# A change to a kernel

A Trainium2 kernel in raw Bass. Each change is traced through the code before it is run; then its result is given, and at the end why.

## The inputs

From the reference program:

~~~python
kernel_name = 'mk_adaln_ffn_d4_seqx_r8_fb1cd3'
~~~

The reference program's inputs, by name, type and shape:

~~~text
x: float32 [4, 256, 256]
fside_BxSxS_0: float32 [4, 256, 256]
cond_512: float32 [4, 64]
L0_cond_w: float32 [256]
L0_cond_u: float32 [256]
L0_ffn_w_gate: float32 [1024, 256]
L0_ffn_w_up: float32 [1024, 256]
L0_ffn_w_down: float32 [256, 1024]
L1_cond_w: float32 [256]
L1_cond_u: float32 [256]
L1_ffn_rw1: float32 [256, 128]
L1_ffn_rw2: float32 [128, 8]
L1_ffn_w1: float32 [8, 256, 1024]
L1_ffn_b1: float32 [8, 1024]
L1_ffn_w2: float32 [8, 1024, 256]
L1_ffn_b2: float32 [8, 256]
L2_cond_w: float32 [256]
L2_cond_u: float32 [256]
L2_ffn_wq_gate: int32 [704, 256]
L2_ffn_s_gate: float32 [704]
L2_ffn_wq_up: int32 [704, 256]
L2_ffn_s_up: float32 [704]
L2_ffn_wq_down: int32 [256, 704]
L2_ffn_s_down: float32 [256]
L3_cond_w: float32 [256]
L3_cond_u: float32 [256]
L3_ffn_ln_w: float32 [256]
L3_ffn_ln_b: float32 [256]
L3_ffn_W1: float32 [1024, 256]
L3_ffn_b1: float32 [1024]
L3_ffn_W2: float32 [256, 1024]
L3_ffn_b2: float32 [256]
~~~

## The kernel

This version passes the check below. Parts that the changes do not touch are left out, as marked.

~~~python
from contextlib import ExitStack
import concourse.bass as bass
from concourse import mybir
P = 128
ALU = mybir.AluOpType
ACT = mybir.ActivationFunctionType
F32 = mybir.dt.float32
F32R = mybir.dt.float32r
BF16 = mybir.dt.bfloat16
I32 = mybir.dt.int32
I16 = mybir.dt.int16
U32 = mybir.dt.uint32
AX = mybir.AxisListType
MAGIC = 1.5 * 2.0 ** 23
def bass_adaln_ffn_stack(nc: bass.Bass, A, out: bass.AP):
    B, S, C = A["x_bsc"].shape[0], 256, 256
    NT = B * S
    T = NT // P
    KC = C // P
# ... lines 20 to 22 left out
    E = A["moe_w1"].shape[0]
# ... lines 24 to 29 left out
    NB = C // 32
    RING = 3
    TILES = (2 * NT + E) // P + E
    with ExitStack() as ctx:
        def sb(name, shape, dt=F32):
            return ctx.enter_context(nc.sbuf_tensor(name, shape, dt))
        def sem(name):
            return ctx.enter_context(nc.semaphore(name))
        x = sb("x", [P, T, C])
        with nc.sbuf_tensor("y2r", [P, 2, 2, KC, 256], F32R) as y2r:
            pass
        v = sb("v", [P, KC, NT])
        with nc.sbuf_tensor("qgu", [P, 2, KC, HQ], F32R) as qgu:
            pass
        ek = sb("ek", [P, KC, NT])
        ekv = sb("ekv", [P, KC, NT])
        g = sb("g", [P, 2, KC, NT])
        y1 = sb("y1", [P, T, C])
        scr = sb("scr", [P, 7360])
        nf, nb, df, db, gv = (scr[:, i * NT:(i + 1) * NT] for i in range(5))
        decay = scr[:, 5 * NT:6 * NT + 1]
        template = scr[:, 6 * NT + 8:7 * NT + 9]
        ratio = sb("ratio", [P, 2, KC, NT])
        yT = sb("yT", [P, KC, NT])
# ... lines 54 to 59 left out
        identf = sb("identf", [P, P])
        identb = sb("identb", [P, P], BF16)
        pick = sb("pick", [P, P], BF16)
        onesf = sb("onesf", [P, P])
# ... lines 64 to 81 left out
        decay0 = [decay, big[:, 9216:9216 + NT + 1], decay, decay]
        silu0 = big[:, 15360:16384].rearrange("p (b n) -> p b n", b=2)
        W2_AT = KC * HI
        EW = W2_AT + IC * C
        hT = [yT[:, k].rearrange("p (c t) -> p c t", c=IC) for k in range(2)]
        W1_AT = RING * EW + NT
# ... lines 88 to 90 left out
        gcT = big[0:2 * E, RING * EW:RING * EW + NT]
        yr = [y1[:], g[:, 0].rearrange("p k (a c) -> p (k a) c", c=C)]
        qgu_i = scr[:, 0:3072].bitcast(I32).rearrange("p (m k h) -> p m k h", m=2, k=KC)
# ... lines 94 to 96 left out
        brf = scr[:, 5120:6400]
        lnb = scr[:, 6400:6656]
        br = scr[:, 6656:7296].bitcast(BF16)
        G = T // 2
# ... lines 101 to 127 left out
        wscale = small[:, 62:65]
        rw1 = sb("rw1", [P, KC, P])
        rw2 = sb("rw2", [P, E])
        cb = sb("cb", [2 * E, C])
        xg = sb("xg", [P, 3, C])
        ygT = sb("ygT", [P, 2, KC, P])
        nident = ygT[:, 0, 0]
        yo = sb("yo", [P, 2, C])
        squares0 = [xg[:, j // 2].bitcast(BF16)[:, (j % 2) * C:(j % 2 + 1) * C] for j in range(6)] + \
                   [yo[:, 0].bitcast(BF16)[:, j * C:(j + 1) * C] for j in range(2)]
# ... lines 138 to 144 stand in the diff
        mask = small[:, 320:448].rearrange("p (t k e) -> p t k e", t=T, k=2)
        nmask = small[:, 448:576].rearrange("p (t k e) -> p t k e", t=T, k=2)
        top = small[:, 576:592].rearrange("p (k t) -> p k t", k=2)
        idx = small[:, 592:608].rearrange("p (k t) -> p k t", k=2)
        act_e = small[:, 608:624].rearrange("p (k e) -> p k e", k=2)
        iota_e = small[:, 624:632]
        iota99 = small[:, 632:640]
        rmax = small[:, 640:648]
        rsum = small[:, 648:656]
        gc = small[:, 656:784].rearrange("p (t m e) -> p t m e", t=T, m=2)
        tmp64 = small[:, 784:848].rearrange("p (t e) -> p t e", t=T)
# ... lines 156 to 162 stand in the diff
        slot_of = sb("slot_of", [P, 3, 2 * T])
        in_slot = yT[:, 0].bitcast(BF16).rearrange("p (n q) -> p n q", n=2 * T)
        in_tile = yT[:, 1, 0:T * TILES].bitcast(BF16).rearrange("p (n j) -> p n j", n=2 * T)
# ... lines 166 to 171 stand in the diff
        tbase = small[:, 88:96]
        iota_t = sb("iota_t", [P, TILES])
        tcmp = sb("tcmp", [P, TILES, E])
        ex3 = small[:, 864:1120].rearrange("p (k n) -> p k n", k=4)
# ... lines 176 to 191 stand in the diff
            stat_sq stat_max stat_tok pow_ready scale_ready q_magic q_tr qT_ready gu_ready
            silu_ready z_ready sq2 amax2 rms2_in rms2_pow scale2 q2_magic q2_tr q2T_ready
            down_ready x_l0 sig1 yT_ready rh_ready rh_gelu logits lg_shift lg_exp masks_ready             gate_ready gcT_tr gcT_ready ps1_ready ps2_ready bias_ready l1_done             w3q w3t w3_copy l2_int xt2_tr sig2 y2_ready y2h_ready y2T_ready gu2_ready silu2_ready h2_ready down2 x_l2             r3_tr r3_copy sig3 y3_ready var3 pow3 hq3 hq3_tr hq3T u3_ready a3_ready g3_ready q3_ready
            q3_tr q3T_ready d3_ready ob_ready x_done stored w3_copy2 r3_copy2 bias_added br_ready b1_ready ld_b1 b1_turned b1s_ready w1_ready y1_stored a_ready b_ready rows_ps rows_ready ek_free zero_row""".split()
# ... lines 196 to 202 stand in the diff
            turns += [(p, c) for c in range(HC2)]
            if p == 0:
                turns += ["x1", "x2"]
            elif p + 2 < G:
                turns += [f"x{p + 2}"]
        bias_banks = (3, 4, 5, 7)
        def bank_of(turn):
            return ps[turns.index(turn) % 3]
        def freed(turn):
            n = turns.index(turn) - 3
# ... lines 213 to 216 left out
        def tile_cols(i):
            return slice(i * P, (i + 1) * P)
        def down_bank(i):
            return ps[4][:, 0:C] if i == T - 1 else ps[2][:, (i % 2) * C:(i % 2 + 1) * C]
# ... lines 221 to 224 left out
        def transpose_w3(pe, te):
            pe.wait_ge(s["w3q"], 2)
            for b in range(4):
                bank = ps[b][:].bitcast(BF16)
                for j in range(8):
                    if b < 2:
                        src = w3q[:, 0, j * C + b * P:j * C + (b + 1) * P]
# ... lines 232 to 237 left out
        def _(sp):
            sp.dma_start(cond[:], A["cond"].unsqueeze(0).to_broadcast([P, B, A["cond"].shape[1]])).then_inc(s["ld_small"], 16)
            sp.dma_start(wu[:], A["wu_cols"]).then_inc(s["ld_small"], 16)
            kT = A["kT"].rearrange("(k p) t -> p k t", p=P)
            sp.dma_start(v[:, 0], kT[:, 0]).then_inc(s["ld_v"], 16)
            sp.dma_start(v[:, 1], kT[:, 1]).then_inc(s["ld_v1"], 16)
            for m, n in enumerate(("gateT", "upT")):
                sp.dma_start(wgu[:, m], A[n].rearrange("(k p) h -> p k h", p=P)).then_inc(s["ld_wgu"], 16)
            sp.dma_start(wd, A["downT"].rearrange("(c p) n -> p c n", p=P)).then_inc(s["ld_wd"], 16)
            sp.dma_start(x[:], A["x_bsc"].rearrange("b (s p) c -> p (b s) c", p=P)).then_inc(s["ld_x"], 16)
            sp.dma_start(rw1[:], A["rw1"].rearrange("(k p) n -> p k n", p=P)).then_inc(s["ld_router"], 16)
            sp.dma_start(rw2[:], A["rw2"]).then_inc(s["ld_router"], 16)
            sp.dma_start(cb[E:2 * E, :], A["moe_b2"]).then_inc(s["ld_b2"], 16)
            sp.dma_start(sgu, A["s_gu"]).then_inc(s["ld_sgu"], 16)
            sp.wait_ge(s["zeroed"], 1)
            sp.dma_start(Y1[0:1, :], zeros[0:1, :]).then_inc(s["zero_row"], 16)
            sp.wait_ge(s["x_l0"], T)
            sp.dma_start(b1r, A["moe_b1"]).then_inc(s["ld_b1"], 16)
            for e in range(E):
                if e == RING:
                    sp.wait_ge(s["table_ready"], 1)
                if e >= RING:
                    last = sp.value_load(table[0:1, 2 * TILES + e - RING:2 * TILES + e - RING + 1], min_val=1, max_val=TILES)
                    sp.wait_ge(s["ps2_ready"], last)
                at = (e % RING) * EW
                sp.dma_start(big[:, at:at + W2_AT].rearrange("p (k i) -> p k i", k=KC),
                             A["moe_w1"][e].rearrange("(k p) i -> p k i", p=P)).then_inc(s["ld_w"], 16)
# ... lines 265 to 270 stand in the diff
                sp.dma_start(out_v[:, i], x[:, i]).then_inc(s["stored"], 16)
            sp.wait_ge(s["stored"], 16 * T)
        @block.gpsimd
        def _(pool):
            gp = nc.gpsimd
            steps = [0]
            def link(ins):
                steps[0] += 1
                ins.then_inc(s["pool_step"], 1)
                pool.wait_ge(s["pool_step"], steps[0])
            gp.memset(zeros[:], 0.0).then_inc(s["zeroed"], 1)
            gp.memset(tri[:], 1.0)
            gp.memset(reset, 1.0)
            gp.memset(identf[:], 0.0)
            gp.memset(nident, 0.0)
            gp.memset(onesf[:], 1.0)
            gp.memset(magic[:, 0:1], MAGIC)
            gp.memset(magic[:, 1:2], -MAGIC)
            gp.memset(pexp, -0.5)
            for w in (decay0[0], decay0[1], template):
                gp.memset(w[:, 0:NT + 1:S], 0.0)
            link(gp.iota(cand[:, 0, :].bitcast(I32), pattern=[[1, E]], base=0, channel_multiplier=0))
            gp.tensor_copy(iota_e, cand[:, 0, :].bitcast(I32))
            link(gp.iota(crow_i[:].bitcast(I32), pattern=[[0, 1]], base=0, channel_multiplier=1))
            gp.tensor_copy(iota_p[:, 0:1], crow_i[:].bitcast(I32))
            link(gp.iota(rowi[:, 0:1].bitcast(I32), pattern=[[0, 1]], base=1, channel_multiplier=1))
# ... lines 297 to 303 stand in the diff
            gp.affine_select(out=tri[:], in_=tri[:], compare_op=ALU.is_gt, fill=0.0, base=0,
                             pattern=[[1, P]], channel_multiplier=-1)
            gp.memset(reset.rearrange("p (e t) -> p e t", t=T)[:, :, 0:1], 0.0).then_inc(s["iota_done"], 1)
            link(gp.affine_select(out=identf[:], in_=identf[:], compare_op=ALU.not_equal, fill=1.0, base=0,
                                  pattern=[[-1, P]], channel_multiplier=1))
            gp.affine_select(out=nident, in_=nident, compare_op=ALU.not_equal, fill=-1.0, base=0,
                             pattern=[[-1, P]], channel_multiplier=1)
            gp.tensor_copy(identb[:], identf[:]).then_inc(s["consts"], 1)
            def power(i, src_sem, n, dst, src, dst_sem):
                pool.wait_ge(src_sem, n)
                gp.tensor_tensor(dst, src, pexp[:, 0:dst.shape[1]], ALU.pow).then_inc(dst_sem, 1)
            power(0, s["stat_tok"], 1, r_, ss, s["pow_ready"])
            for q in range(T // 2):
                power(q, s["rms2_in"], q + 1, r_[:, 2 * q:2 * q + 2], ss[:, 2 * q:2 * q + 2], s["rms2_pow"])
            for b in range(T // 2):
                pool.wait_ge(s["y1_ready"], b + 1)
                gp.dma_start(Y1[1 + 2 * b * P:1 + (2 * b + 2) * P, :].rearrange("(t p) c -> p t c", p=P),
                             y1[:, 2 * b:2 * b + 2]).then_inc(s["y1_stored"], 16)
# ... lines 322 to 356 stand in the diff
        def _(act):
            sc = nc.scalar
            steps = [0]
            def link(ins):
                steps[0] += 1
                ins.then_inc(s["act_step"], 1)
                act.wait_ge(s["act_step"], steps[0])
            act.wait_ge(s["ld_small"], 32)
            link(sc.activation(ew[:], wu[:, 0], ACT.Exp))
            link(sc.activation(ew[:], ew[:], ACT.Exp, scale=-1.0))
# ... lines 367 to 486 left out
            for h in range(2):
                for k in range(KC):
                    act.wait_ge(s["y1_tr"], 2 * h + k + 1)
# ... lines 490 to 500 left out
            def copy_w1(j):
                at = act.value_load(table[0:1, j:j + 1], min_val=0, max_val=(RING - 1) * EW)
                landed = act.value_load(table[0:1, TILES + j:TILES + j + 1], min_val=32, max_val=32 * E)
                act.wait_ge(s["ld_w"], landed)
                if j >= 3:
                    act.wait_ge(s["ps1_ready"], 2 * (j - 3) + 2)
                elif j == 2:
                    act.wait_ge(s["y1_stored"], 16 * (T // 2))
                sc.activation(w1c[j % 3], big[:, bass.ds(at, W2_AT)], ACT.Copy).then_inc(s["w1_ready"], 1)
            act.wait_ge(s["table_ready"], 1)
# ... lines 511 to 513 left out
            def copy_xT(j):
                act.wait_ge(s["xt_ready"], j + 1)
                if j >= 2:
                    act.wait_ge(s["ps1_ready"], 2 * (j - 1))
                sc.activation(ygT[:, j % 2].rearrange("p k t -> p (k t)"), ps[0][:, 0:C], ACT.Copy).then_inc(s["xt_copy"], 1)
            def gelu_tile(j):
                if j >= 2:
                    act.wait_ge(s["ps2_ready"], j - 1)
                for c in range(IC):
                    if c % 4 == 0:
                        act.wait_ge(s["ps1_ready"], 2 * j + c // 4 + 1)
                    ins = sc.activation(hT[j % 2][:, c], ps[1 + 2 * (j % 2) + c // 4][:, (c % 4) * P:(c % 4 + 1) * P], ACT.Gelu,
                                        bias=b1s[:, c, j:j + 1])
                    if c % 4 == 3:
                        ins.then_inc(s["h1_ready"], 1)
            def store_yo(j):
                act.wait_ge(s["ps2_ready"], j + 1)
# ... lines 531 to 538 stand in the diff
            copy_w1(1)
            def load_w3():
                act.wait_ge(s["ek_free"], 1)
                act.dma_start(w3nat[0].rearrange("p (c k) -> p c k", c=HC3),
                              A["w3a"].rearrange("(p c) k -> p c k", c=HC3)).then_inc(s["ld_w3"], 16)
                act.dma_start(w3nat[1].rearrange("p (c k) -> p c k", c=KC),
                              A["w3b"].rearrange("(c p) k -> p c k", p=P)).then_inc(s["ld_w3"], 16)
            def load_l2():
                for m, n in enumerate(("q_gateT", "q_upT")):
                    act.dma_start(qgu_i[:, m], A[n].rearrange("(k p) h -> p k h", p=P)).then_inc(s["ld_l2"], 16)
                act.dma_start(qd.bitcast(I32), A["q_downT"].rearrange("(c p) n -> p c n", p=P)).then_inc(s["ld_l2"], 16)
            def load_rows():
                act.wait_ge(s["ratio_ready"], 4)
                for dst, n in ((sdrow, "s_down"), (lnw, "ln_w"), (lnb, "ln_b"), (brf[:, 0:H3], "b3a"), (brf[:, H3:H3 + C], "b3b")):
                    act.dma_start(dst, A[n].unsqueeze(0).to_broadcast([P, A[n].shape[0]])).then_inc(s["ld_l3rows"], 16)
            for j in range(TILES):
                if j == 15:
                    load_w3()
                elif j == 17:
                    load_rows()
                elif j == 18:
# ... lines 560 to 619 left out
            def copy_ob(i):
# ... lines 621 to 623 left out
                sc.activation(ob[i % 2], ps[7][:, 0:C], ACT.Copy).then_inc(s["ob_ready"], 1)
            act.wait_ge(s["ld_sgu"], 16)
# ... lines 626 to 628 left out
            for p in range(G + 2):
                if 1 <= p <= G:
                    sigmoid_l3(p - 1)
                if p >= 1 and p + 1 < G:
# ... lines 633 to 635 left out
                if p < G:
# ... lines 637 to 639 left out
                if p < G:
# ... lines 641 to 643 left out
                if p >= 1 and p + 1 < G:
                    head_y2(p + 1)
                if p < G:
# ... lines 647 to 651 left out
                if 1 <= p <= G:
# ... lines 653 to 657 left out
                if 1 <= p <= G:
# ... lines 659 to 661 left out
        def _(dve):
            ve = nc.vector
            steps = [0]
            def link(ins):
                steps[0] += 1
                ins.then_inc(s["dve_step"], 1)
                dve.wait_ge(s["dve_step"], steps[0])
# ... lines 669 to 671 left out
            dve.wait_ge(s["ld_small"], 32)
            link(ve.tensor_reduce(tf[:, 0], cond[:], AX.X, ALU.add))
            ve.tensor_scalar(tf[:, 0], tf[:, 0], -1.0, 80.0, ALU.mult, ALU.min).then_inc(s["tf_sum"], 1)
            dve.wait_ge(s["ld_v"], 16)
# ... lines 676 to 686 left out
            def sweep(n, of_den, back=None):
# ... lines 688 to 699 left out
                if not back:
                    ve.tensor_tensor_scan(fwd, decay0[n][:, 0:NT], src, 0.0, ALU.mult, ALU.add).then_inc(s["swept"], 1)
                if back is not False:
                    ve.tensor_tensor_scan(bwd[:, ::-1], decay0[n][:, NT:0:-1], src[:, ::-1], 0.0,
# ... lines 704 to 718 left out
            def newton(n):
# ... lines 720 to 722 left out
                link(ve.scalar_tensor_tensor(d, d, 2.0, r0[n], ALU.subtract, ALU.mult))
            def y0_of(n):
                d = dc[n]
                dve.wait_ge(s["num_ps"], n + 1)
                for h in range(2):
                    c = slice(h * 512, (h + 1) * 512)
# ... lines 729 to 734 left out
            def rt1_of(n, b, src):
                c = slice((n % KC) * P, (n % KC + 1) * P)
                return ve.scalar_tensor_tensor(rt1[:, 2 * b:2 * b + 2, c], dc[n % 2][:, b * 256:(b + 1) * 256].rearrange("p (t c) -> p t c", t=2),
                                               tf[:, 0, b:b + 1], src.rearrange("p (t c) -> p t c", t=2), ALU.mult, ALU.mult)
            def late_ratio(n):
# ... lines 740 to 742 left out
                ve.tensor_tensor_scan(df, decay[:, 0:NT], ek[:, k], 0.0, ALU.mult, ALU.add)
                ve.tensor_tensor_scan(db[:, ::-1], decay[:, NT:0:-1], ek[:, k, ::-1], 0.0, ALU.mult, ALU.add)
                ve.tensor_tensor_scan(num, decay[:, 0:NT], ekv[:, k], 0.0, ALU.mult, ALU.add)
                ve.tensor_tensor_scan(nb[:, ::-1], decay[:, NT:0:-1], ekv[:, k, ::-1], 0.0, ALU.mult, ALU.add)
                dve.wait_ge(s["euk_ready"], n + 1)
                link(ve.tensor_tensor(gk, gk, ek[:, k], ALU.subtract))
# ... lines 749 to 759 left out
                for b in range(B):
                    c = slice(b * S, (b + 1) * S)
                    ins = ve.scalar_tensor_tensor(num[:, c], df[:, c], tf[:, 3, b:b + 1], num[:, c], ALU.mult, ALU.mult)
                ins.then_inc(s["ratio_ready"], 1)
                dve.wait_ge(s["ratio_ready"], n - 3)
# ... lines 765 to 771 left out
            link(ve.tensor_scalar(wmean, ps[7][:, 0:3], 1.0 / (C * H0), 1e-5, ALU.mult, ALU.max))
# ... lines 773 to 785 left out
            for h in range(2):
                ve.tensor_reduce(amax[:, 4 * h:4 * h + 4], y0t[:, 4 * h:4 * h + 4], AX.X, ALU.max,
# ... lines 788 to 791 left out
            ve.tensor_scalar(ss, ss, 1.0 / C, 1e-6, ALU.mult, ALU.add).then_inc(s["stat_tok"], 1)
# ... lines 793 to 801 left out
            int8_scale(slice(0, T), 1)
# ... lines 803 to 805 left out
            def q0T_of(q):
                dve.wait_ge(s["q_tr"], q + 1)
                ve.tensor_scalar(q0T[:, :, q * 256:(q + 1) * 256],
                                 ps[4 + (q + 2) % 4][:].rearrange("p (k t) -> p k t", k=KC), MAGIC, None,
                                 ALU.subtract).then_inc(s["qT_ready"], 1)
# ... lines 811 to 818 left out
            def amax_z(i):
                dve.wait_ge(s["z_ready"], 2 * i + 2)
                ve.tensor_reduce(amax[:, i:i + 1], z[:, i % 4], AX.X, ALU.max,
# ... lines 822 to 836 left out
            link(ve.scalar_tensor_tensor(dc[0], dc[0], 2.0, r0[2], ALU.subtract, ALU.mult))
            dve.wait_ge(s["ld_x"], 16)
            for p in range(T // 2):
                a, b = 2 * p, 2 * p + 1
                c = slice(a, a + 2)
# ... lines 842 to 855 left out
                elif p == 2:
# ... lines 857 to 861 left out
                elif p <= 2:
# ... lines 863 to 869 left out
                elif p == 1:
# ... lines 871 to 878 left out
            for b in range(T // 2):
# ... lines 880 to 882 left out
                elif b == 2:
# ... lines 884 to 886 left out
                ve.tensor_tensor(yb, yb, rt1[:, 2 * b:2 * b + 2], ALU.mult).then_inc(s["y1_ready"], 1)
# ... lines 888 to 893 left out
            link(ve.tensor_reduce(rmax, l_ps, AX.X, ALU.max))
            ve.tensor_tensor(lg, l_ps, rmax.unsqueeze(2).to_broadcast([P, T, E]), ALU.subtract).then_inc(s["lg_shift"], 1)
            dve.wait_ge(s["lg_exp"], 1)
            link(ve.tensor_reduce(rsum, pr, AX.X, ALU.add))
# ... lines 898 to 901 left out
            for k in range(2):
                link(ve.tensor_reduce(top[:, k], pr, AX.X, ALU.max))
                link(ve.tensor_tensor(cand, pr, top[:, k].unsqueeze(2).to_broadcast([P, T, E]), ALU.is_equal))
                link(ve.scalar_tensor_tensor(cand, cand, -99.0, io_99, ALU.mult, ALU.add))
                link(ve.tensor_reduce(idx[:, k], cand, AX.X, ALU.min))
# ... lines 907 to 911 left out
            dve.wait_ge(s["cum_ready"], 1)
            cum_ps, tot_ps = ps[3][:, 0:T * E], ps[3][:, T * E:2 * T * E]
            link(ve.tensor_tensor_scan(incl, reset, tot_ps, 0.0, ALU.mult, ALU.add))
            link(ve.tensor_tensor(offs, incl, tot_ps, ALU.subtract))
            link(ve.tensor_tensor(offs, offs, cum_ps, ALU.add))
            link(ve.tensor_scalar(nti, incl.rearrange("p (e t) -> p e t", t=T)[:, :, T - 1], 1.0 / P, 0.5 + 1.0 / 512, ALU.mult, ALU.add))
            link(ve.tensor_scalar(nti, nti, MAGIC, MAGIC, ALU.add, ALU.subtract))
            link(ve.tensor_tensor_scan(tend, onesf[:, 0:E], nti, 0.0, ALU.mult, ALU.add))
            link(ve.tensor_tensor(tbase, tend, nti, ALU.subtract))
            link(ve.tensor_scalar(tbase, tbase, float(P), None, ALU.mult))
            link(ve.scalar_tensor_tensor(slot, offs, 1.0, tbase.unsqueeze(2).to_broadcast([P, E, T]), ALU.add, ALU.add))
# ... lines 923 to 929 stand in the diff
            ve.scalar_tensor_tensor(slot_of[:, 1], slot_of[:, 0], -float(P), flat, ALU.mult, ALU.add)
            link(ve.tensor_tensor(in_tile, iota_t[:].unsqueeze(1).to_broadcast([P, 2 * T, TILES]),
                                  slot_of[:, 0].unsqueeze(2).to_broadcast([P, 2 * T, TILES]), ALU.is_equal))
            ve.tensor_tensor(holds[:, :, 0], in_tile, iota_i[:].rearrange("p k t -> p (k t)").unsqueeze(2).to_broadcast([P, 2 * T, TILES]), ALU.mult)
            ve.tensor_scalar(holds[:, :, 1], in_tile, iota_p[:, 1:2], None, ALU.mult).then_inc(s["b_ready"], 1)
            for k in range(2):
                c = slice(k * T, (k + 1) * T)
                ve.tensor_tensor(in_slot[:, c], iota_r[:].unsqueeze(1).to_broadcast([P, T, P]),
                                 slot_of[:, 1, c].unsqueeze(2).to_broadcast([P, T, P]), ALU.is_equal).then_inc(s["a_ready"], 1)
            link(ve.tensor_tensor(tcmp[:], iota_t[:].unsqueeze(2).to_broadcast([P, TILES, E]),
                                  tend.unsqueeze(1).to_broadcast([P, TILES, E]), ALU.is_ge))
            link(ve.tensor_reduce(te_[:, 0], tcmp[:], AX.X, ALU.add))
            link(ve.tensor_scalar(te_[:, 0], te_[:, 0], float(E - 1), None, ALU.min))
            link(ve.tensor_scalar(te_[:, 1], te_[:, 0], float(RING), -float(RING), ALU.is_ge, ALU.mult))
            link(ve.tensor_scalar(te_[:, 2], te_[:, 0], 2.0 * RING, -float(RING), ALU.is_ge, ALU.mult))
            link(ve.tensor_tensor(te_[:, 1], te_[:, 1], te_[:, 2], ALU.add))
            link(ve.tensor_tensor(te_[:, 1], te_[:, 1], te_[:, 0], ALU.add))
            ve.tensor_scalar(table[:, 0:TILES], te_[:, 1], float(EW), None, ALU.mult)
            ve.tensor_scalar(table[:, TILES:2 * TILES], te_[:, 0], 32.0, 32.0, ALU.mult, ALU.add)
            ve.tensor_scalar(of_tile[:], te_[:, 0], iota_p[:, 0:1], None, ALU.is_equal)
            ve.tensor_copy(table[:, 2 * TILES:], tend).then_inc(s["table_ready"], 1)
# ... lines 951 to 960 stand in the diff
            link(ve.tensor_tensor(gate, gate, tmp64, ALU.add))
            link(ve.tensor_reduce(act_e, ps[7][:, 0:2 * T * E].rearrange("p (t k e) -> p k e t", t=T, k=2), AX.X, ALU.add))
            link(ve.tensor_scalar(act_e, act_e, 1.0, None, ALU.min))
            for k in range(2):
                link(ve.tensor_tensor(nmask[:, :, k], nmask[:, :, k], act_e[:, k].unsqueeze(1).to_broadcast([P, T, E]), ALU.mult))
                link(ve.tensor_tensor(nmask[:, :, k], nmask[:, :, k], top[:, k].unsqueeze(2).to_broadcast([P, T, E]), ALU.mult))
            link(ve.tensor_tensor(coef, nmask[:, :, 0], nmask[:, :, 1], ALU.add))
            ve.tensor_tensor(gate, gate, coef, ALU.add).then_inc(s["gate_ready"], 1)
            def block_scales(n=64, ex3=ex3):
                link(ve.tensor_scalar(ex3[:, 0, 0:n].bitcast(I32), ex3[:, 0, 0:n].bitcast(I32), 0x7F800000, None, ALU.bitwise_and))
# ... lines 971 to 975 left out
            dve.wait_ge(s["ld_w3"], 32)
            for m in range(2):
                w3v = w3nat[m].rearrange("p (n j) -> p n j", j=32)
                half = ex_w[m][:, 1].unsqueeze(2).to_broadcast([P, 64, 32])
                link(ve.tensor_reduce(ex_w[m][:, 0], w3v, AX.X, ALU.max, apply_absolute_value=True))
# ... lines 981 to 983 left out
                ve.tensor_tensor(w3q[:, m].rearrange("p (n j) -> p n j", j=32), w3v, half, ALU.subtract).then_inc(s["w3q"], 1)
            dve.wait_ge(s["ld_l2"], 48)
            dve.wait_ge(s["w3q"], 2)
            ve.tensor_scalar(qgu[:], qgu_i, 128.0, None, ALU.subtract)
            dve.wait_ge(s["ld_l3rows"], 16 * 5)
            ve.scalar_tensor_tensor(qd, qd.bitcast(I32), 128.0, sdrow.unsqueeze(1).to_broadcast([P, HC2, C]),
                                    ALU.subtract, ALU.mult).then_inc(s["l2_int"], 1)
            for b in range(2):
                dve.wait_ge(s["w3t"], b + 1)
                ve.tensor_copy(w3T[:, 0, b * 1024:(b + 1) * 1024], ps[b][:].bitcast(BF16)).then_inc(s["w3_copy"], 1)
            for b in range(2):
                dve.wait_ge(s["r3_tr"], b + 1)
                ve.tensor_copy(r3t[:, 2 * b:2 * b + 2].rearrange("p t c -> p (t c)"), ps[4 + b][:]).then_inc(s["r3_copy"], 1)
            dve.wait_ge(s["br_ready"], 1)
            ve.tensor_copy(b1t.rearrange("p (r i) -> p r i", r=HC3),
                           br[:, 0:H3].rearrange("p (i r) -> p r i", r=HC3)).then_inc(s["b1_ready"], 1)
            def pair(w, p):
                return w[:, 2 * p:2 * p + 2].rearrange("p t c -> p (t c)")
            def combine(p):
# ... lines 1003 to 1009 stand in the diff
            def scale_y2(p):
                dve.wait_ge(s["sig2"], p + 1)
                c = slice(256 * p, 256 * (p + 1))
                ve.tensor_tensor(yT[:, :, c], yT[:, :, c], ratio[:, 0, :, c], ALU.mult).then_inc(s["y2_ready"], 1)
            def rest_y2(p):
                dve.wait_ge(s["y2h_ready"], p + 1)
                c = slice(256 * p, 256 * (p + 1))
                if p >= 2:
                    dve.wait_ge(s["gu2_ready"], HC2 * (p - 1))
                ve.tensor_tensor(y2r[:, p % 2, 1], yT[:, :, c], y2r[:, p % 2, 0].bitcast(F32), ALU.subtract).then_inc(s["y2T_ready"], 1)
# ... lines 1020 to 1043 left out
            def norm_apply(p):
                for t in range(2):
                    ins = ve.scalar_tensor_tensor(xh[:, t], res[:, 2 * p + t], mv3[:, 2 * p + t, 0:1], lnw, ALU.subtract, ALU.mult)
# ... lines 1047 to 1051 left out
            def norm_scales(p):
                hb3 = hb.rearrange("p t (n j) -> p (t n) j", j=32)
                link(ve.tensor_reduce(ex3[:, 0, 0:16], hb3, AX.X, ALU.max, apply_absolute_value=True))
                link(block_scales(16))
            def norm_quant(p):
# ... lines 1057 to 1062 left out
                ve.tensor_tensor(hq[p % 2].rearrange("p t (n j) -> p (t n) j", j=32), xh3,
                                 ex3[:, 1, 0:16].unsqueeze(2).to_broadcast([P, 16, 32]), ALU.subtract).then_inc(s["hq3"], 1)
# ... lines 1065 to 1068 left out
            def gelu_scales(i):
                dve.wait_ge(s["g3_ready"], i + 1)
                top3 = ex3[:, 0, 0:32]
                link(ve.tensor_reduce(top3, gl3[i % 2].rearrange("p (r n q) -> p n r q", r=HC3, q=4), AX.XY, ALU.max, apply_absolute_value=True))
                link(ve.tensor_scalar(top3.bitcast(I32), top3.bitcast(I32), 0x7F800000, None, ALU.bitwise_and))
                link(ve.tensor_scalar(top3, top3, 2.0 ** -120, None, ALU.max))
                bits = top3.bitcast(I32).unsqueeze(2).to_broadcast(by_block)
                ve.tensor_scalar(inverse.bitcast(I16).rearrange("p (n q) -> p n q", q=4), bits, -1.0 / 65536, 260.0 * 128, ALU.mult, ALU.add)
                link(ve.tensor_scalar(unit.bitcast(I16).rearrange("p (n q) -> p n q", q=4), bits, 1.0 / 65536, -6.0 * 128, ALU.mult, ALU.add))
            def gelu_quant(i):
# ... lines 1079 to 1082 left out
                link(ve.tensor_scalar(t, t, MAGIC, MAGIC, ALU.add, ALU.subtract))
# ... lines 1084 to 1094 left out
            dve.wait_ge(s["ld_sgu"], 16)
# ... lines 1096 to 1098 left out
            for p in range(G + 2):
                if 1 <= p <= G:
                    add_l2(p - 1)
                if 3 <= p <= G:
                    finish_tile(2 * p - 5)
                if 1 <= p <= G:
                    norm_stats(p - 1)
                if p >= 1 and p + 1 < G:
                    scale_y2(p + 1)
                if p < G:
# ... lines 1109 to 1111 left out
                if 1 <= p <= G:
                    norm_apply(p - 1)
                if p < G:
                    gate_l2(p, 1)
                if 1 <= p <= G:
                    norm_scales(p - 1)
                if p < G:
                    gate_l2(p, 2)
                if p >= 1 and p + 1 < G:
                    rest_y2(p + 1)
                if 1 <= p <= G:
                    norm_quant(p - 1)
                if p < G:
                    gate_l2(p, 3)
                if 2 <= p <= G:
# ... lines 1127 to 1129 left out
                if p < G:
# ... lines 1131 to 1134 left out
                if 1 <= p <= G:
# ... lines 1136 to 1140 left out
                if p + 2 < G:
# ... lines 1142 to 1145 left out
        def _(pe):
            te = nc.tensor
            def add_up(bank, n, part, of_den, tiles):
# ... lines 1149 to 1151 left out
                if part == 0:
                    pe.wait_ge(s["ek_ready" if of_den else "ekv_ready"], k + 1)
                elif part == 1:
                    pe.wait_ge(s["euk_ready" if of_den else "gv0_ready"], n + 1)
                else:
                    pe.wait_ge(s["swept"], 4 * n + (part - 1) + (0 if of_den else 2))
                src, unit = ((minus, nident), (plus, identf[:]), (fwd, identf[:]), (bwd, identf[:]))[part]
                for i in tiles:
                    at = i - tiles[0]
                    ins = te.matmul(ps[bank + at // 4][:, (at % 4) * P:(at % 4 + 1) * P], src[:, tile_cols(i)], unit,
                                    start=(part == 0 and at % 4 == 0), stop=(part == 3 and at % 4 == 3))
                if part == 3:
                    ins.then_inc(s["den_ps" if of_den else "num_ps"], 1)
            def add_all(bank, n, of_den, tiles=tuple(range(T))):
                for part in range(4):
                    add_up(bank, n, part, of_den, tiles)
# ... lines 1168 to 1171 left out
            te.matmul(ps[7][:, 0:3], onesf[:], wsum, start=True, stop=True).then_inc(s["wabs_sum"], 1)
# ... lines 1173 to 1178 left out
            for part in range(3):
                add_up(2, 2, part, False, tuple(range(T)))
# ... lines 1181 to 1190 left out
            def turn_y0(q):
                for i in (2 * q, 2 * q + 1):
                    pe.wait_ge(s["q_magic"], i + 1)
                    for k in range(KC):
                        ins = te.transpose(ps[4 + (q + 2) % 4][:, k * 256 + (i % 2) * P:k * 256 + (i % 2 + 1) * P],
                                           y0t[:, i, k * P:(k + 1) * P], identf[:])
                ins.then_inc(s["q_tr"], 1)
            def turn(i):
                pe.wait_ge(s["q2_magic"], i + 1)
                for h in range(2):
                    if i >= 1:
                        pe.wait_ge(s["q2T_ready"], 2 * i - 1 + h)
                    for c in range(4):
                        ins = te.transpose(ps[h][:, c * P:(c + 1) * P], z[:, i % 4, (4 * h + c) * P:(4 * h + c + 1) * P], identf[:])
# ... lines 1205 to 1225 left out
            for p in range(1, T // 2):
# ... lines 1227 to 1233 left out
                elif p == 2:
# ... lines 1235 to 1258 left out
            def ratio_to_tokens(l, bank, dst_sem):
                for i in range(T):
                    for k in range(KC):
                        ins = te.transpose(ps[bank + i // 2][:, (i % 2) * C + k * P:(i % 2) * C + (k + 1) * P],
                                           ratio[:, l % 2, k, tile_cols(i)], identf[:])
# ... lines 1264 to 1266 left out
            for h in range(2):
                pe.wait_ge(s["y1_ready"], 2 * h + 2)
                for k in range(KC):
                    for i in range(4):
                        ins = te.transpose(ps[4 + 2 * h + k][:, i * P:(i + 1) * P], y1[:, 4 * h + i, k * P:(k + 1) * P], identf[:])
                    ins.then_inc(s["y1_tr"], 1)
# ... lines 1273 to 1283 left out
            te.matmul(ps[3][:, T * E:2 * T * E], onesf[:], msum, start=True, stop=True)
            te.matmul(ps[7][:, 0:2 * T * E], onesf[:], small[:, 320:448], start=True, stop=True).then_inc(s["cum_ready"], 1)
# ... lines 1286 to 1291 left out
            def turn_gates(h):
# ... lines 1293 to 1295 left out
                else:
                    pe.wait_ge(s["rows_ready"], 1)
                for i in range(4):
                    ins = te.transpose(ps[6][0:2 * E, i * P:(i + 1) * P], gc[:, 4 * h + i].rearrange("p m e -> p (m e)"), identf[:])
                ins.then_inc(s["gcT_tr"], 1)
            def x_transpose(j):
                pe.wait_ge(ld_xg[j % 3], 16 * (j // 3 + 1))
                if j >= 1:
                    pe.wait_ge(s["xt_copy"], j)
                for k in range(KC):
                    ins = te.transpose(ps[0][:, k * P:(k + 1) * P], xg[:, j % 3, k * P:(k + 1) * P], identf[:])
                ins.then_inc(s["xt_ready"], 1)
            def down_tile(j, at):
                pe.wait_ge(s["h1_ready"], 2 * j + 2)
                if j >= 2:
                    pe.wait_ge(s["yo_ready"], j - 1)
                for c in range(IC):
                    ins = te.matmul(ps[5 + 2 * (j % 2)][:, 0:C], hT[j % 2][:, c], big[:, bass.ds(at + (W2_AT + c * C), C)],
                                    start=(c == 0), stop=(c == IC - 1))
                ins.then_inc(s["ps2_ready"], 1)
            pe.wait_ge(s["table_ready"], 1)
# ... lines 1317 to 1322 left out
            for j in range(TILES):
                at = pe.value_load(table[0:1, j:j + 1], min_val=0, max_val=(RING - 1) * EW)
                pe.wait_ge(s["w1_ready"], j + 1)
                pe.wait_ge(s["xt_copy"], j + 1)
                if j >= 2:
                    pe.wait_ge(s["h1_ready"], 2 * (j - 1))
                for c in range(IC):
# ... lines 1330 to 1332 left out
                    if c % 4 == 3:
                        ins.then_inc(s["ps1_ready"], 1)
# ... lines 1335 to 1340 left out
                before = at
            down_tile(TILES - 1, before)
            transpose_w3(pe, te)
            pe.wait_ge(s["ratio_ready"], 4)
            pe.wait_ge(s["yo_ready"], TILES)
# ... lines 1346 to 1350 left out
            pe.wait_ge(s["ld_b2"], 16)
            pe.wait_ge(s["ld_cb"], 16)
            pe.wait_ge(s["gcT_ready"], 2)
            for i in range(T):
                ins = te.matmul(ps[bias_banks[i // 2]][:, (i % 2) * C:(i % 2 + 1) * C], gcT[:, tile_cols(i)], cb[:], start=True, stop=True)
                if i % 2:
                    ins.then_inc(s["bias_ready"], 1)
            def x_to_channels(p):
# ... lines 1359 to 1362 left out
                for k in range(KC):
                    for t in range(2):
                        ins = te.transpose(bank_of(f"x{p}")[:, k * 256 + t * P:k * 256 + (t + 1) * P],
                                           x[:, 2 * p + t, k * P:(k + 1) * P], identf[:])
                ins.then_inc(s["xt2_tr"], 1)
            def gate_up_l2(p, c):
# ... lines 1369 to 1372 left out
                for part in range(2):
                    if c == 0:
                        pe.wait_ge(s["y2T_ready" if part else "y2h_ready"], p + 1)
                    for m in range(2):
                        for k in range(KC):
                            ins = te.matmul(bank_of((p, c))[:, m * 256:(m + 1) * 256], qgu[:, m, k, c * P:(c + 1) * P],
                                            y2r[:, p % 2, part, k], start=(part == 0 and m == 0 and k == 0),
                                            stop=(part == 1 and m == 1 and k == KC - 1))
                ins.then_inc(s["gu2_ready"], 1)
            def down_l2(p, t):
# ... lines 1383 to 1385 left out
                for c in range(HC2):
                    ins = te.matmul(ps[3][:, t * C:(t + 1) * C], h2T[p % 2][:, c, t * P:(t + 1) * P], qd[:, c],
# ... lines 1388 to 1399 left out
            def up_l3(i):
                pe.wait_ge(s["hq3T"], i // 2 + 1)
                for h in range(2):
                    if i >= 1:
                        pe.wait_ge(s["a3_ready"], 2 * i - 1 + h)
                    elif h == 0:
# ... lines 1406 to 1409 left out
                    te.matmul(ps[4 + h][:], pick[:], b1t[:, h * 512:(h + 1) * 512], start=False, stop=True).then_inc(s["u3_ready"], 1)
# ... lines 1411 to 1419 left out
            def down_l3(i):
# ... lines 1421 to 1423 left out
                else:
                    pe.wait_ge(s["bias_added"], G)
                for c in range(HC3):
                    te.matmul(ps[7][:, 0:C], q3T[i % 2][:, c], w3T[:, 1, c * C:(c + 1) * C], start=(c == 0), stop=False)
                te.matmul(ps[7][:, 0:C], pick[:], br[:, H3:H3 + C], start=False, stop=True).then_inc(s["d3_ready"], 1)
            x_to_channels(0)
            pe.wait_ge(s["l2_int"], 1)
            for p in range(G + 2):
                if p >= 1 and p + 1 < G:
                    x_to_channels(p + 1)
                if p < G:
# ... lines 1435 to 1437 left out
                if p < G:
# ... lines 1439 to 1441 left out
                if p < G:
                    for c in range(2, HC2):
                        gate_up_l2(p, c)
                if 1 <= p <= G:
# ... lines 1446 to 1449 left out
                if p < G:
# ... lines 1451 to 1453 left out
                if 1 <= p <= G:
                    up_l3(2 * p - 1)
                if p < G:
# ... lines 1457 to 1459 left out
def kernel(**inputs):
# ... lines 1461 to 1464 left out
    B, S, C = a["x"].shape
# ... lines 1466 to 1470 left out
    arrays = {
        "x_bsc": a["x"],
        "xT": a["x"].reshape(B * S, C).T,
        "kT": a["fside_BxSxS_0"].reshape(B * S, C).T,
# ... lines 1475 to 1499 left out
    A = {n[3:]: nc.dram_tensor(n, w.shape, mybir.dt.from_np(w.dtype), kind="ExternalInput").ap()
         for n, w in arrays.items()}
    out = nc.dram_tensor("out_x", (B, S, C), F32, kind="ExternalOutput").ap()
# ... lines 1503 to 1505 left out
~~~

## The check

Each version is built for the chip and then run in the instruction-level simulator with its race detector on. The run must end, and the outputs must be finite and agree with the reference within bounds. A version can fail by a data race, a semaphore race, a deadlock, NaN or inf, wrong values, a read of memory that it has not written, or a refusal by the build. The simulator fills memory that was never written with NaN and refuses most reads of bytes that still belong to an earlier tile. The race detector takes semaphore waits and drains, with what follows from them, as order. Queue order serves between TensorE's matmuls and transposes, except in the row-tile case below; on another engine it does not order a compute instruction's write after an earlier compute instruction's read, whatever the distance. It also counts as data races, when nothing orders them, two engines on one PSUM bank and 32-partition quadrant, reads included; two matmuls from different row tiles of one tiling mode into one bank and quadrant; and two Pool instructions in which different Q7 cores both read or both write the same 16 partitions, the cores being counted from each operand's start partition. A wait on an engine's compute instruction covers its earlier compute instructions. Most reads of SBUF or PSUM bytes last written under another tensor's name are refused, padding included.

## Change 1, to the kernel above

~~~diff
--- before.py
+++ after.py
@@ -138,7 +138,7 @@
         zeros = sb("zeros", [P, C])
         tri = sb("tri", [P, P])
         Y1 = nc.dram_tensor("token_rows", (1 + NT, C), F32, kind="Internal").ap()
-        YG = nc.dram_tensor("slot_outputs", (TILES * P, C), F32, kind="Internal").ap()
+        YT = nc.dram_tensor("choice_rows", (1 + 2 * NT + E, C), F32, kind="Internal").ap()
         lg = small[:, 128:192].rearrange("p (t e) -> p t e", t=T)
         pr = small[:, 192:256].rearrange("p (t e) -> p t e", t=T)
         cand = small[:, 256:320].rearrange("p (t e) -> p t e", t=T)
@@ -156,7 +156,6 @@
         rt = sb("rt", [P, 6, T * E])
         msum, incl, offs, slot, reset, ctiles = (rt[:, i] for i in range(6))
         posf = small[:, 96:112].rearrange("p (k t) -> p k t", k=2)
-        posi = sb("posi", [P, 2, T], U32)
         iota_p = sb("iota_p", [P, 2])
         iota_r = sb("iota_r", [P, P], BF16)
         iota_i = sb("iota_i", [P, 2, T], BF16)
@@ -166,6 +165,8 @@
         holds = yT[:, 1, 256:256 + T * 2 * TILES].bitcast(BF16).rearrange("p (n m j) -> p n m j", n=2 * T, m=2)
         rowf = sb("rowf", [P, 2, TILES])
         rowi = sb("rowi", [P, TILES], U32)
+        rowo = sb("rowo", [P, TILES], U32)
+        row_c = sb("row_c", [P, 3, TILES])
         of_tile = sb("of_tile", [P, TILES])
         nti = small[:, 72:80]
         tend = small[:, 80:88]
@@ -176,16 +177,14 @@
         ex_w = [ex3, tcmp[:].rearrange("p t e -> p (t e)").rearrange("p (k n) -> p k n", k=3)]
         te_ = sb("te_", [P, 3, TILES])
         table = sb("table", [P, 2 * TILES + E], I32)
-        crow = sb("crow", [P, E])
-        crow_f = sb("crow_f", [P, 1])
         crow_i = sb("crow_i", [P, 1], U32)
         sgu = small[:, 848:860].rearrange("p (m c) -> p m c", m=2)
         st3 = small[:, 1120:1168].rearrange("p (t s) -> p t s", t=T)
         mv3 = small[:, 1168:1184].rearrange("p (t s) -> p t s", t=T)
         pexp = small[:, 1184:1192]
         hrT = db
-        NAMES = """zeroed ld_sgu ld_v ld_small ld_w ld_w3 ld_cb y1_ready y1_tr cum_ready pos_ready
-            table_ready crow_ready xt_ready xt_copy h1_ready ld_b2
+        NAMES = """zeroed ld_sgu ld_v ld_small ld_w ld_w3 ld_cb y1_ready y1_tr cum_ready
+            table_ready rowo_ready xt_ready xt_copy h1_ready ld_b2
             yo_ready ld_v1 ld_wgu ld_wd ld_x ld_router ld_l2 ld_l3rows consts iota_done
             act_step dve_step pool_step tf_sum tf_ready tf2_ready decay_ready sx_ready ek_raw ek_ready ekv_ready clamped euk_ready
             ratio_ready gv0_ready swept den_ps num_ps dc_ready n3_taken r0_ready num_used wabs wabs_sum wscale_ready w_ternary y0_ready
@@ -196,7 +195,7 @@
         s = {n: sem(n) for n in NAMES}
         ld_xg = [sem(f"ld_xg_{i}") for i in range(3)]
         yg_stored = [sem(f"yg_stored_{i}") for i in range(2)]
-        ld_yr = [sem(f"ld_yr_{i}") for i in range(T)]
+        ld_yr = [sem(f"ld_yr_{p}") for p in range(G)]
         block = ctx.enter_context(nc.Block())
         turns = ["x0"]
         for p in range(G):
@@ -265,6 +264,15 @@
                 sp.dma_start(big[:, at + W2_AT:at + EW].rearrange("p (c n) -> p c n", c=IC),
                              A["moe_w2"][e].rearrange("(c p) n -> p c n", p=P)).then_inc(s["ld_w"], 16)
                 sp.wait_ge(s["ld_w"], 32 * (e + 1))
+            for b in range(2):
+                sp.wait_ge(yg_stored[b], 16 * (TILES // 2))
+            sp.dma_start(cb[0:E, :], YT[1 + 2 * NT:1 + 2 * NT + E, :]).then_inc(s["ld_cb"], 16)
+            sp.wait_ge(s["ratio_ready"], 4)
+            sp.wait_ge(s["ps1_ready"], 2 * TILES)
+            for p in range(G):
+                for k in range(2):
+                    at = 1 + k * NT + 2 * p * P
+                    sp.dma_start(yr[k][:, 2 * p:2 * p + 2], YT[at:at + 2 * P, :].rearrange("(t p) c -> p t c", p=P)).then_inc(ld_yr[p], 16)
             out_v = out.rearrange("b (s p) c -> p (b s) c", p=P)
             for i in range(T):
                 sp.wait_ge(s["x_done"], i + 1)
@@ -297,7 +305,7 @@
             gp.tensor_copy(iota_p[:, 1:2], rowi[:, 0:1].bitcast(I32))
             link(gp.iota(xg[:, 0, 0:P].bitcast(I32), pattern=[[1, P]], base=0, channel_multiplier=0))
             gp.tensor_copy(iota_r[:], xg[:, 0, 0:P].bitcast(I32))
-            link(gp.iota(xg[:, 1, 0:2 * T].bitcast(I32), pattern=[[0, 2], [1, T]], base=0, channel_multiplier=0))
+            link(gp.iota(xg[:, 1, 0:2 * T].bitcast(I32), pattern=[[1, 2 * T]], base=0, channel_multiplier=0))
             gp.tensor_copy(iota_i[:], xg[:, 1, 0:2 * T].bitcast(I32).rearrange("p (k t) -> p k t", k=2))
             link(gp.iota(table[:, 0:TILES], pattern=[[1, TILES]], base=0, channel_multiplier=0))
             gp.tensor_copy(iota_t[:], table[:, 0:TILES])
@@ -322,35 +330,40 @@
             pool.wait_ge(s["y1_stored"], 16 * (T // 2))
             pool.wait_ge(s["zero_row"], 16)
             pool.wait_ge(s["rows_ready"], 1)
-            for j in range(TILES):
-                if j >= 3:
-                    pool.wait_ge(s["xt_ready"], j - 2)
-                gp.indirect_dma_start(out=xg[:, j % 3], out_offset=None, in_=Y1,
-                                      in_offset=bass.IndirectOffsetOnAxis(ap=rowi[:, j:j + 1], axis=0)).then_inc(ld_xg[j % 3], 16)
-            for j in range(3):
-                pool.wait_ge(ld_xg[j], 16 * (TILES // 3))
-            link(gp.memset(pick[:], 0.0))
-            for row in (0, 64, 96):
-                link(gp.memset(pick[row:row + 1, :], 1.0))
-            pool.wait_ge(s["ld_l3rows"], 16 * 5)
-            link(gp.tensor_copy(br, brf))
-            link(gp.tensor_tensor(brf[64:P], brf[64:P], br[64:P], ALU.subtract))
-            link(gp.tensor_copy(br[64:P], brf[64:P]))
-            link(gp.tensor_tensor(brf[96:P], brf[96:P], br[96:P], ALU.subtract))
-            gp.tensor_copy(br[96:P], brf[96:P]).then_inc(s["br_ready"], 1)
-            pool.wait_ge(s["br_ready"], 1)
-            for b in range(2):
-                pool.wait_ge(yg_stored[b], 16 * (TILES // 2))
-            pool.wait_ge(s["crow_ready"], 1)
-            pool.wait_ge(s["pos_ready"], 1)
-            pool.wait_ge(s["ratio_ready"], 4)
-            gp.indirect_dma_start(out=cb[0:E, :], out_offset=None, in_=YG,
-                                  in_offset=bass.IndirectOffsetOnAxis(ap=crow_i[0:E, :], axis=0)).then_inc(s["ld_cb"], 16)
-            for i in range(T):
-                for k in range(2):
-                    gp.indirect_dma_start(out=yr[k][:, i], out_offset=None, in_=YG,
-                                          in_offset=bass.IndirectOffsetOnAxis(ap=posi[:, k, i:i + 1], axis=0))\
-                      .then_inc(ld_yr[i], 16)
+            def bias_term(n):
+                if n == 0:
+                    link(gp.memset(pick[:], 0.0))
+                    for row in (0, 64, 96):
+                        link(gp.memset(pick[row:row + 1, :], 1.0))
+                    pool.wait_ge(s["ld_l3rows"], 16 * 5)
+                    link(gp.tensor_copy(br, brf))
+                elif n == 4:
+                    gp.tensor_copy(br[96:P], brf[96:P]).then_inc(s["br_ready"], 1)
+                elif n == 2:
+                    link(gp.tensor_copy(br[64:P], brf[64:P]))
+                else:
+                    part = slice(64, P) if n == 1 else slice(96, P)
+                    link(gp.tensor_tensor(brf[part], brf[part], br[part], ALU.subtract))
+            for j in range(TILES + 5):
+                if j < TILES:
+                    if j >= 3:
+                        pool.wait_ge(s["xt_ready"], j - 2)
+                    gp.indirect_dma_start(out=xg[:, j % 3], out_offset=None, in_=Y1,
+                                          in_offset=bass.IndirectOffsetOnAxis(ap=rowi[:, j:j + 1], axis=0)).then_inc(ld_xg[j % 3], 16)
+                if j == 5:
+                    pool.wait_ge(s["rowo_ready"], 1)
+                if j >= 5:
+                    pool.wait_ge(s["yo_ready"], j - 4)
+                if j >= 6:
+                    pool.wait_ge(yg_stored[(j - 6) % 2], 16 * ((j - 6) // 2 + 1))
+                if j >= 5:
+                    gp.indirect_dma_start(out=YT, out_offset=bass.IndirectOffsetOnAxis(ap=rowo[:, j - 5:j - 4], axis=0),
+                                          in_=yo[:, (j - 5) % 2], in_offset=None).then_inc(yg_stored[(j - 5) % 2], 16)
+                if TILES - 1 <= j < TILES + 4:
+                    if j == TILES - 1:
+                        for b in range(3):
+                            pool.wait_ge(ld_xg[b], 16 * (TILES // 3))
+                    bias_term(j - TILES + 1)
             for p in range(G):
                 power(p, s["var3"], p + 1, r_[:, 2 * p:2 * p + 2], ss[:, 2 * p:2 * p + 2], s["pow3"])
         @block.scalar
@@ -531,8 +544,6 @@
                 if j >= 2:
                     act.wait_ge(yg_stored[j % 2], 16 * (j // 2))
                 sc.activation(yo[:, j % 2], ps[5 + 2 * (j % 2)][:, 0:C], ACT.Copy).then_inc(s["yo_ready"], 1)
-                act.wait_ge(s["yo_ready"], j + 1)
-                act.dma_start(YG[j * P:(j + 1) * P, :], yo[:, j % 2]).then_inc(yg_stored[j % 2], 16)
             sc.preload_act_table(ACT.Gelu)
             act.wait_ge(s["b1s_ready"], 1)
             copy_xT(0)
@@ -923,7 +934,6 @@
             for k in range(2):
                 link(ve.tensor_tensor(tmp64, mask[:, :, k], slot.rearrange("p (e t) -> p t e", t=T), ALU.mult))
                 link(ve.tensor_reduce(posf[:, k], tmp64, AX.X, ALU.add))
-            ve.tensor_copy(posi[:], posf).then_inc(s["pos_ready"], 1)
             flat = posf.rearrange("p k t -> p (k t)")
             link(ve.tensor_scalar(slot_of[:, 0], flat, 1.0 / P, -0.5 + 1.0 / 256, ALU.mult, ALU.add))
             link(ve.tensor_scalar(slot_of[:, 0], slot_of[:, 0], MAGIC, MAGIC, ALU.add, ALU.subtract))
@@ -951,10 +961,13 @@
             dve.wait_ge(s["rows_ps"], 1)
             link(ve.tensor_copy(rowf[:, 0], ps[6][:, TILES:2 * TILES]))
             link(ve.scalar_tensor_tensor(rowf[:, 1], ps[6][:, 0:TILES], float(P), rowf[:, 0], ALU.mult, ALU.add))
-            ve.tensor_copy(rowi[:], rowf[:, 1]).then_inc(s["rows_ready"], 1)
-            link(ve.tensor_tensor(crow[:], tbase, identf[:, 0:E], ALU.mult))
-            link(ve.tensor_reduce(crow_f[:], crow[:], AX.X, ALU.add))
-            ve.tensor_copy(crow_i[:], crow_f[:]).then_inc(s["crow_ready"], 1)
+            link(ve.tensor_scalar(rowf[:, 0], rowf[:, 1], NT + 0.5, -float(NT), ALU.is_gt, ALU.mult))
+            ve.tensor_tensor(rowi[:], rowf[:, 0], rowf[:, 1], ALU.add).then_inc(s["rows_ready"], 1)
+            ve.tensor_copy(row_c[:, 0, 0:1], onesf[:, 0:1])
+            ve.tensor_tensor(row_c[:, 0, 1:TILES], te_[:, 0, 1:TILES], te_[:, 0, 0:TILES - 1], ALU.subtract)
+            link(ve.tensor_scalar(row_c[:, 1], te_[:, 0], 1.0 + 2 * NT, identf[:, 0:1], ALU.add, ALU.mult))
+            link(ve.tensor_tensor(row_c[:, 2], row_c[:, 0], row_c[:, 1], ALU.mult))
+            ve.tensor_tensor(rowo[:], row_c[:, 2], rowf[:, 1], ALU.add).then_inc(s["rowo_ready"], 1)
             gate, coef = gc[:, :, 1], gc[:, :, 0]
             ve.tensor_tensor(gate, mask[:, :, 0], top[:, 0].unsqueeze(2).to_broadcast([P, T, E]), ALU.mult)
             link(ve.tensor_tensor(tmp64, mask[:, :, 1], top[:, 1].unsqueeze(2).to_broadcast([P, T, E]), ALU.mult))
@@ -1003,7 +1016,7 @@
                 dve.wait_ge(s["bias_ready"], p + 1)
                 ve.tensor_tensor(pair(x, p), pair(x, p), ps[bias_banks[p]][:], ALU.add).then_inc(s["bias_added"], 1)
                 for i in (2 * p, 2 * p + 1):
-                    dve.wait_ge(ld_yr[i], 32)
+                    dve.wait_ge(ld_yr[p], 32)
                     dve.wait_ge(s["bias_added"], p + 1)
                     link(ve.scalar_tensor_tensor(x[:, i], yr[0][:, i], top[:, 0, i:i + 1], x[:, i], ALU.mult, ALU.add))
                     ve.scalar_tensor_tensor(x[:, i], yr[1][:, i], top[:, 1, i:i + 1], x[:, i], ALU.mult, ALU.add).then_inc(s["l1_done"], 1)
~~~

### Trace

1. The hunks, in order.
- `YG` becomes `YT`, with `1 + 2 * NT + E` rows.
- `posi` goes; `rowo` (U32) and `row_c` are added; `crow` and `crow_f` go.
- `pos_ready` and `crow_ready` go; `rowo_ready` is added; `ld_yr` has G semaphores instead of T.
- SP gains waits on `yg_stored`, `ratio_ready` and `ps1_ready`, a load of `cb[0:E]`, and loads of `yr` on `ld_yr[p]`.
- The iota behind `iota_i` runs 0..15 instead of 0..7 twice.
- Pool's gather loop gains a scatter of `yo` into `YT` and the split `bias_term`; the gathers from `YG` go.
- ACT loses its store of `yo`.
- DVE drops `posi`, folds `rowi`, builds `rowo`, and `combine` waits on `ld_yr[p]`.

2. Sizes. `small[:, 128:192]` holds T·E = 64 and `iota_e` has 8 columns, so E = 8, T = 8, NT = 1024, G = 4. TILES = 2056 // 128 + 8 = 24. `YT` has 2057 rows.

3. Row numbers. `holds` carries n = k·8 + t and p + 1, so `rowf[:, 1]` = 128·n + p + 1 = 1 + k·NT + token, from 1 to 2048, and 0 for an empty slot. The values 0..15 are exact in bf16. The fold subtracts 1024 above 1024.5: row 1024 stays, 1025 gives 1, 2048 gives 1024, all inside `Y1`. The add reads `rowf[:, 0]` behind a `link`.

4. The bias rows. `slot` = `offs + 1.0 + tbase`, so slot 0 of an expert's first tile is free and `rowf[:, 1]` is 0 there. `nti` = round(n/128 + 0.502) gives 1 for n = 0 and 127 and 2 for n = 128, so each expert owns a tile and `te_[:, 0]` steps by 0 or 1. `row_c[:, 1]` is (expert + 2049) on partition 0 only. The product gives rows 2049..2056, each written once, which matches `YT[2049:2057]`. The two unlinked writes to `row_c[:, 0]` precede the `link` on `row_c[:, 1]`, and a wait on an engine's compute instruction covers its earlier compute instructions. Each token row 1..2048 has one slot, so SP reads no unwritten row.

5. Row 0. Every other empty slot scatters to row 0. Across DMAs, the wait on the previous scatter's `yg_stored` at j ≥ 6 orders them: j = 6 awaits `yg_stored[0]` ≥ 16, j = 28 awaits `yg_stored[0]` ≥ 192, which is tile 22. Inside one DMA the index repeats. The Trainium skill, "DMA: Bandwidth & Descriptors", says that one writer's data lands in a repeated row. Row 0 is never read, so values are safe. Whether the detector flags this is not stated, and it stays a possible race.

6. Can the Pool loop deadlock? At j = 5 it awaits `xt_ready` ≥ 3, gathers tile 5, awaits `yo_ready` ≥ 1 and scatters tile 0. At j = 12 it awaits `xt_ready` ≥ 10 and `yo_ready` ≥ 8. ACT's `store_yo(j)` needs scatter j − 2, issued on trip j + 3, which needs `xt_ready` ≥ j + 1 and `yo_ready` ≥ j − 1, both earlier work. The gather for tile m needs `yo_ready` ≥ m − 5 from trip m − 1. TensorE's transpose lookahead is in omitted lines 1335 to 1340. The buffer `ygT` has two halves and `copy_xT(j)` awaits `ps1_ready` ≥ 2(j − 1), which keeps the lookahead well under five. `bias_term(0)` at j = 23 awaits `ld_l3rows`; ACT issues `load_rows` at j = 17 behind `ratio_ready` ≥ 4, whose DVE position is not printed. `rowo_ready` is raised right after `rows_ready`. No cycle shows.

7. `bias_term` runs n = 0..4 on j = 23..27 in the old order, with the links kept. The wait `pool.wait_ge(s["br_ready"], 1)` goes; the later Pool work (scatter, `power`) touches neither `br` nor `brf`, and DVE has its own wait.

8. SP's loads into `yr`. Both `yg_stored` reach 192 after all 24 scatters. `yr[0]` is `y1` and `yr[1]` is `g[:, 0]`; `ratio_ready` ≥ 4 is carried over, and `ps1_ready` ≥ 48 is added. The last scatter follows Pool's `y1_stored` wait, which orders the reads of `y1` through `yg_stored`. `cb[0:E]` is read by TensorE behind `ld_cb` ≥ 16, one DMA.

9. `ld_yr[p]` counts. SP issues two DMAs per p: k = 0 writes `yr[0][:, 2p:2p+2]`, k = 1 writes `yr[1][:, 2p:2p+2]`. For p = 0 the rows are 1..256 and 1025..1280; for p = 3 they are 769..1024 and 1793..2048. The total is 2 · 16 = 32. `combine` waits for 32 for both i, which is the full count, so only both completions meet it. The constant 32 is unchanged from before, when two gathers fed each `ld_yr[i]`, and it agrees.

10. `yg_stored` waits. Pool now issues the increments, and ACT waits for 16·(j // 2) before rewriting `yo[:, j % 2]`. Could a later scatter fill that count? The next scatter on that semaphore is tile j itself, which needs `yo_ready` ≥ j + 1, raised after ACT's wait. Pool's own wait at trip j precedes its next issue. Each wait has one set of increments. `ld_xg[b]` ≥ 128 at j = 23 is the full count of 8 gathers.

11. New DVE neighbours. `ve.tensor_tensor(rowi[:], ...)` writes U32 from fp32 inputs; `ve.tensor_scalar(table[:, 0:TILES], ...)` shows an integer output on VectorE, and the values are exact below 2^24. `rowf[:, 0]` is read by the linked `scalar_tensor_tensor` and then rewritten, so the link orders the write after the read. `rowf[:, 1]` is only read afterwards. `te_[:, 0]` was written behind links. `identf[:, 0:1]` is an fp32 pointer scalar starting on partition 0, and `crow` read `identf` at the same place. `onesf` is read earlier by the `tend` scan. `crow_i` is still written by Pool's iota and copied once, and its later DVE write is gone.

12. Removed waits. `pos_ready` and `crow_ready` guarded only the removed gathers. ACT's `yo_ready` self-wait ordered the copy before its store; Pool's wait on `yo_ready` ≥ j − 4 now does that for tile j − 5. That self-wait also gave ACT knowledge of its own completion; the next write to the same `yo` half is behind `yg_stored`, which follows `yo_ready`. TensorE's reuse of banks 5 and 7 waits on `yo_ready` directly. The removed `posi` copy was an unlinked read of `posf`.

13. Weighing. No printed line gives a certain fault. Indices stay in bounds, every row read is written, and the semaphore counts agree. The riskiest new access is the scatter into `YT` row 0, closed across DMAs by `pool.wait_ge(yg_stored[(j - 6) % 2], ...)`, with the repeated index inside one DMA left as the open risk. A cycle through omitted loop lines is a smaller one. The forecast is a pass.

Verdict before the run: it passes the check (chance of passing: 70 in 100).

### Result

The version failed with a data race.

~~~text
RaceCondition: Serialization hazard (Pool instruction with Q7 core 4 reading SBUF partitions 64-79 then Pool instruction with Q7 core 0 reading SBUF partitions 64-79): the earlier instruction completes at semaphore $242 >= 160 and engine Pool has only waited for $242 >= 144 when the current instruction issues; two Q7 cores both reading, or both writing, the same 16 SBUF partitions at the same time can corrupt data and hang the Pool engine (seen on trn2 hardware). Make the Pool engine wait for the earlier instruction's completion before it issues the current one.
Earlier instruction:
I-442 :  PL DMACopy out=[dt.float32@choice_rows_set:[[256, 2057], [1, 256]]] in=[dt.float32@yo_set+256:[[512, 128], [1, 256]], dt.uint32@rowo_set+19:[[24, 128], [1, 1]], R[Pool_last_index_440]] queue=qPoolDynamic mode=Copy oob_is_err=True cce_op=AluOpType.bypass single_packet=False ant_dge_precooked=False  update:S[yg_stored_1]+=16
Current instruction:
I-443 :  PL TensorTensor out=[dt.float32@scr_set+476160:[[7360, 64], [1, 1280]]] in=[dt.float32@scr_set+476160:[[7360, 64], [1, 1280]], dt.bfloat16@scr_set+955392:[[14720, 64], [1, 1280]]] op=AluOpType.subtract  update:S[pool_step]++1
~~~

## Trying a fix

I-442 is tile 19's scatter (`rowo_set+19`), issued at j = 24: tenth on `yg_stored[1]`, complete at 160. Pool's wait for tile 17 reached only 144. I-443 is `bias_term(1)`: the subtract on `brf[64:P]`, scr column 5120, from partition 64. Cores count from there, so core 0 reads partitions 64-79 while the scatter's core 4 may still read them. Interleaving `bias_term` with the scatters set this off; trips 25 to 27 repeat it. The slip also runs backwards: `bias_term(4)` reads `brf[96:P]` unlinked, and scatter 23 follows at j = 28 without the removed `br_ready` wait. A repair can await each scatter before the shifted bias operations, and the last copy before the next scatter. Waits in place keep the interleaving and issue order.

~~~diff
--- before.py
+++ after.py
@@ -340,4 +340,5 @@
                 elif n == 4:
                     gp.tensor_copy(br[96:P], brf[96:P]).then_inc(s["br_ready"], 1)
+                    pool.wait_ge(s["br_ready"], 1)
                 elif n == 2:
                     link(gp.tensor_copy(br[64:P], brf[64:P]))
@@ -364,4 +365,6 @@
                         for b in range(3):
                             pool.wait_ge(ld_xg[b], 16 * (TILES // 3))
+                    else:
+                        pool.wait_ge(yg_stored[(j - 5) % 2], 16 * ((j - 5) // 2 + 1))
                     bias_term(j - TILES + 1)
             for p in range(G):
~~~

Trips 24 to 27 now await tiles 19 to 22 at counts 160, 176, 176 and 192, so no scatter is in flight beside a bias operation on partition 64 or 96. The `br_ready` wait covers the copy before scatter 23. Every awaited increment is already issued, so no new cycle arises, and no later increment can fill the counts. SP's loads into `yr` and the new bias rows may still hide a fault, which leaves moderate doubt. Chance of passing: 82 in 100.

The patched version passed the check.

The run confirms that the two hunks together clear the message; the patched version was not run on a chip, and no run tested the `br_ready` hunk alone. The patch cures the fault. It gives up the overlap of scatters 19 to 22 with the bias terms. "no scatter is in flight beside a bias operation on partition 64 or 96" is too wide: at j = 23 the `pick` memsets there, which only write, still follow scatter 18 unawaited.

## Why change 1 failed

The check's rule decides: in two Pool instructions with no completion wait or drain between them, different Q7 cores may not both read, or both write, the same 16 partitions, the cores being counted from each operand's start partition.

Before the change, these lines stood between the full `ld_xg` waits and the `br_ready` wait, with no Pool DMA in flight.

The message reports corruption and hangs on trn2. The Trainium skill, "GPSIMD Engine Reference", has a pair of cores generate DMA descriptors, and warns of a read after another core's write.

The trace in hindsight. Step 7 went wrong in its inference: "the later Pool work (scatter, `power`) touches neither `br` nor `brf`". That assumed that only shared bytes matter between Pool instructions. The check's stated rule concerns cores and partitions, reads included, whatever the tensor.

The step placed `bias_term` on j = 23..27 but never listed each term's neighbour. The `yg_stored` wait there covers tile j − 6, not the scatter of tile j − 5 issued just before the term. Step 10 counted the `ld_xg` waits, which the change carries over from the old code, without asking why the scatter had no equal.

Dismissing the `br_ready` wait rested on the same inference; the patched version restores it.

Step 13's "No printed line gives a certain fault" was false: the scatter, the slice and the missing wait are all printed. It also ranked the repeated row 0 as the main risk. The patched version keeps that scatter, so the checker did not object. The counts in steps 2 to 6, 9 and 10 hold.

To carry over. When Pool instructions count their cores from different start partitions, as the bias slices and the Pool-issued indirect DMAs do here, check each against the earlier ones not yet awaited. Where different cores would both read, or both write, the same 16 partitions, a wait for the earlier one's full completion or an explicit drain must lie between them, even when they share no tensor.
